# A change to a kernel

A Trainium2 kernel in raw Bass. Each change is traced through the code before it is run; then its result is given, and at the end why.

## The inputs

The reference program's inputs, by name, type and shape:

~~~text
x: float32 [16, 128, 256]
ctx_512: float32 [16, 128, 64]
L0_xattn_Wq: float32 [256, 256]
L0_xattn_Wkv_expand: float32 [512, 64]
L0_xattn_Wout: float32 [256, 256]
L0_ffn_gate_w: float32 [256, 32]
L0_ffn_w_gate: float32 [32, 256, 96]
L0_ffn_w_up: float32 [32, 256, 96]
L0_ffn_w_down: float32 [32, 96, 256]
~~~

## The kernel

This version passes the check below. Parts that the changes do not touch are left out, as marked.

~~~python
from contextlib import ExitStack
import concourse.bass as bass
from concourse import mybir
F32 = mybir.dt.float32
BF16 = mybir.dt.bfloat16
I32 = mybir.dt.int32
ALU = mybir.AluOpType
ACT = mybir.ActivationFunctionType
ET = mybir.EngineType
AX_X = mybir.AxisListType.X
P = 128
NB, D = 16, 256
NH, HD = 16, 16
SEG, DIL = 64, 2
GR = SEG // DIL
NG = P // GR
PAIRS = D // 32
LAT = 64
NE, INTER, TOPK = 32, 96, 8
# ... lines 20 to 42 left out
class Steps:
    def __init__(self, sem, names):
        self.sem, self.names = sem, names.split()
    def at(self, tile, name):
        return len(self.names) * tile + self.names.index(name) + 1
def there(tile):
    return not isinstance(tile, int) or tile >= 0
ROOT = "veps half shift seed n1 n2 n3 z c1 c2 c3 c4"
def first_token(g):
    return SEG * (g // DIL) + g % DIL
def build(nc, x, ctx_in, wq, wkv, wout, gate_w, w_gate, w_up, w_down, out):
    stack = ExitStack()
    with stack:
        def sb(name, shape, dt=F32):
            return stack.enter_context(nc.sbuf_tensor(name, shape, dt))
        def sem(name):
            return stack.enter_context(nc.semaphore(name))
        xg = [nc.dram_tensor(f"queues{h}", (XG_ROWS, XW), F32).ap() for h in range(PARTS)]
        yg = [nc.dram_tensor(f"results{h}", (Y_ROWS, D), F32).ap() for h in range(PARTS)]
        bank = [stack.enter_context(nc.psum_tensor(f"bank{i}", [P, 512], F32)) for i in range(8)]
        pA, pC, pX, pO, pW = bank[0], bank[1], bank[2], bank[3], bank[4]
# ... lines 64 to 66 left out
        x1 = sb("x1", [P, 2, D])
# ... lines 68 to 72 left out
        gw = sb("gw", [P, 2, NE])
        wqT = sb("wqT", [P, 2, D])
        woT = sb("woT", [P, 2, D])
        wkvT = sb("wkvT", [P, 2 * D])
        ident = sb("ident", [P, P])
        identb = sb("identb", [P, P], BF16)
        causal = sb("causal", [P, P], BF16)
        before = sb("before", [P, P], BF16)
        onesb = sb("onesb", [P, P], BF16)
        ones32 = sb("ones32", [P, NE])
        own = sb("own", [P, D])
        qmask = sb("qmask", [P, 2])
# ... lines 85 to 106 left out
        cT = sb("cT", [P, P])
        kP = sb("kP", [P, 2, 2, 4, P])
        vX = sb("vX", [P, 2, PAIRS, 4, HD])
        xT = sb("xT", [P, 2, 2, P])
        qS = sb("qS", [P, 2, 2, P])
# ... lines 112 to 116 left out
        rX = sb("rX", [P, NH, HD])
        rT = sb("rT", [P, 2, P])
        oT = sb("oT", [P, 2, P])
        yB = sb("yB", [P, D])
# ... lines 121 to 125 left out
        pickb = sb("pickb", [P, NE], BF16)
        seen = sb("seen", [P, NE], BF16)
# ... lines 128 to 132 left out
        posg = sb("posg", [P, NE])
# ... lines 134 to 165 left out
        tab_g = sb("tab_g", [1, PARTS, TAB + 2 * LEAD], I32)
        tab_w = sb("tab_w", [1, PARTS, TAB + 2 * LEAD], I32)
        tab_x = sb("tab_x", [1, PARTS, TAB + 2 * LEAD], I32)
        tab_d = sb("tab_d", [1, PARTS, TAB], I32)
        tab_p = sb("tab_p", [1, PARTS, NE], I32)
        tab_n = sb("tab_n", [1, PARTS], I32)
        tab_t = sb("tab_t", [1, PARTS], I32)
        tab_f = sb("tab_f", [1, 2, TAB])
        shift_y = sb("shift_y", [P, PARTS, NE])
        xt = sb("xt", [P, UN, XW])
        xtT = sb("xtT", [P, 2, 2, P])
        th = sb("th", [P, 2, INTER])
        tg = sb("tg", [P, 2, INTER])
        hg = sb("hg", [P, 2, INTER])
        hT = sb("hT", [INTER, 2, P])
        wcol = sb("wcol", [P, UN])
        ys = sb("ys", [P, UN, D])
        fin = sb("fin", [P, 2, D])
        x_in = [sem("x_in0"), sem("x_in1")]
        ctx_loaded = sem("ctx_loaded")
        small_loaded = sem("small_loaded")
# ... lines 187 to 203 stand in the diff
        peF = [{n: sem(f"peF{h}_{n}") for n in ("xT", "gu", "hT", "y")} for h in range(PARTS)]
        actF = [{n: sem(f"actF{h}_{n}") for n in ("xT", "th")} for h in range(PARTS)]
        dveF = [{n: sem(f"dveF{h}_{n}") for n in ("w", "tg", "hg", "hT", "y")} for h in range(PARTS)]
        drained = sem("drained")
        xt_free = sem("xt_free")
        poolY = Steps(sem("poolY"), "slot row eqs sum16 sum8 sum4 sum2 sum1 idx")
        dveC = Steps(sem("dveC"), f"s0 a0 s1 a1 {ROOT} y0 y1")
        scattered = [sem(f"scattered{k}") for k in range(2)]
        idle_zero = sem("idle_zero")
        pad_zero = [sem(f"pad_zero{h}") for h in range(PARTS)]
        tail_zero = [sem(f"tail_zero{h}") for h in range(PARTS)]
        results_in = [sem(f"results_in{h}") for h in range(PARTS)]
        xt_in = [[sem(f"xt_in{h}_{k}") for k in range(UN)] for h in range(PARTS)]
        y_out = [[sem(f"y_out{h}_{k}") for k in range(UN // 2)] for h in range(PARTS)]
        added = [sem(f"added{b}") for b in range(NB)]
        stored = [sem(f"stored{k}") for k in range(2)]
        gate_v = w_gate.rearrange("e (p k) i -> p e (k i)", k=2)
        up_v = w_up.rearrange("e (p k) i -> p e (k i)", k=2)
        down_v = w_down.rearrange("e i d -> i e d")
        wgu_v = wgu[:, :].rearrange("p (e g k) -> p e g k", e=NE, g=2)
        block = stack.enter_context(nc.Block())
        def three_stages(eng, step, tables):
            def at(k, par):
                if isinstance(k, int):
                    step(*(t if 0 <= t < NB else None for t in (k, k - 1, k - 2)), par)
                else:
                    step(k, k - 1, k - 2, par)
# ... lines 231 to 251 left out
        def _(sp):
# ... lines 253 to 277 left out
            for h in range(PARTS):
# ... lines 279 to 293 left out
                for t, row in zip((2, 3, 4, 5), rows_of(UN)):
                    if t >= UN:
                        sp.wait_ge(peF[h]["xT"], t - UN + 1)
# ... lines 297 to 300 left out
                with sp.Fori(0, rounds) as j:
                    rows = rows_of(j * UN + 2 * UN)
                    for u in range(UN):
                        t = j * UN + u
                        turned, written = sp.snap(t + 3), sp.snap(t + 1)
                        sp.wait_ge(peF[h]["xT"], turned)
# ... lines 307 to 323 left out
        def _(pool):
# ... lines 325 to 334 left out
            put(pool.memset, ident[:, :], 0.0)
            put(pool.memset, causal[:, :], 0.0)
            put(pool.memset, onesb[:, :], 1.0)
            put(pool.memset, ones32[:, :], 1.0)
            put(pool.memset, qmask[:, :], float(HD) ** -0.5)
# ... lines 340 to 344 left out
            put(pool.memset, seen[:, :], 0.0)
            for tab in (tab_g, tab_w, tab_x):
                put(pool.memset, tab[:, :, :], 0)
            for m in (ident,):
# ... lines 349 to 351 left out
            for g in range(NG):
                rows = slice(GR * g, GR * (g + 1))
                put(pool.memset, own_v[rows, :, g % DIL, :], 1.0)
                for k, most in ((0, HD - 1), (1, -HD)):
                    put(pool.affine_select, out=qmask[rows, k:k + 1], in_=qmask[rows, k:k + 1],
# ... lines 357 to 361 left out
                put(pool.affine_select, out=before[rows, :].rearrange("p (a b i) -> p a b i", a=2, b=2),
                                       in_=onesb[rows, :].rearrange("p (a b i) -> p a b i", a=2, b=2),
                                       compare_op=ALU.is_gt, fill=0.0, base=-first_token(g),
                                       pattern=[[SEG, 2], [1, 2], [DIL, GR]], channel_multiplier=-DIL)
            put(pool.affine_select, out=upto[:, :], in_=onesb[0:NE, 0:NE], compare_op=ALU.is_ge, fill=0.0,
                                   base=0, pattern=[[1, NE]], channel_multiplier=-1)
            put(pool.affine_select, out=under[:, :], in_=onesb[0:NE, 0:NE], compare_op=ALU.is_gt, fill=0.0,
# ... lines 369 to 374 left out
            put(pool.tensor_copy, identb[:, :], ident[:, :])
# ... lines 376 to 381 left out
            def mask_x(a, par):
# ... lines 383 to 386 left out
                if there(a - 2):
                    pool.wait_ge(peA.sem, peA.at(a - 2, "o"))
                pool.tensor_tensor(gm[:, par, :], xs[:, bass.ds(a, 1), :].rearrange("p a d -> p (a d)"),
                                   own[:, :], ALU.mult).then_inc(poolA.sem, 1)
                pool.tensor_copy(ct[:, par, 0:LAT], cs[:, bass.ds(a, 1), :].rearrange("p a d -> p (a d)")
                                 ).then_inc(poolA.sem, 1)
            def step(a, b, r, par):
                if a is not None and not (isinstance(a, int) and a == NB - 1):
                    mask_x(a + 1, 1 - par)
                if r is not None:
                    h = part[0]
                    pool.wait_ge(dveR.sem, dveR.at(r, "idx"))
                    pool.tensor_copy(xs[:, bass.ds(r, 1), :].rearrange("p r d -> p (r d)"), x2[:, par, 0:D]
                                     ).then_inc(kept, 1)
                    for k in range(TOPK):
                        pool.indirect_dma_start(
                            xg[h], bass.IndirectOffsetOnAxis(ap=xidx[:, par, k:k + 1], axis=0),
                            x2[:, par, :], None,
                            bounds_check=last_row, oob_is_err=False).then_inc(scattered[par], 16)
# ... lines 406 to 413 left out
            for h in range(PARTS):
                for b in range(START[h], START[h + 1]):
# ... lines 416 to 418 left out
                    pool.tensor_tensor(slz[:, 1, :], slz[:, 0, :], shift_y[:, h, :], ALU.add).then_inc(s, 1)
                    pool.wait_ge(s, poolY.at(b, "row"))
                    pool.tensor_tensor(eqsY[:, :, :], slz[:, 1, :].unsqueeze(1).to_broadcast([P, TOPK, NE]),
                                       eq[:, b, :, :], ALU.mult).then_inc(s, 1)
                    for n in (16, 8, 4, 2, 1):
                        pool.wait_ge(s, poolY.at(b, {16: "eqs", 8: "sum16", 4: "sum8", 2: "sum4", 1: "sum2"}[n]))
                        pool.tensor_tensor(eqsY[:, :, 0:n], eqsY[:, :, 0:n], eqsY[:, :, n:2 * n], ALU.add
                                           ).then_inc(s, 1)
                    pool.wait_ge(s, poolY.at(b, "sum1"))
                    pool.tensor_scalar(yidx[:, b, :], eqsY[:, :, 0], zrow[:, 0:1], None, ALU.add).then_inc(s, 1)
                    pool.wait_ge(s, poolY.at(b, "idx"))
            for h in range(PARTS):
                pool.wait_ge(kept, START[h + 1])
                pool.wait_ge(results_in[h], 16)
                for k in range(TOPK):
                    for b in range(START[h], START[h + 1]):
                        if k:
                            pool.wait_ge(added[b], 16 * k)
                        pool.indirect_dma_start(
                            xs[:, b, :], None, yg[h],
                            bass.IndirectOffsetOnAxis(ap=yidx[:, b, k:k + 1], axis=0),
                            bounds_check=Y_ROWS - 1, oob_is_err=True, compute_op=ALU.add
                        ).then_inc(added[b], 16)
        @block.tensor
        def _(pe):
            pe.wait_ge(consts, N_CONST)
            pe.wait_ge(small_loaded, 16 * 4)
            for m in range(2):
                for kk in range(2):
                    pe.transpose(bank[4][:, (kk * 2 + m) * P:(kk * 2 + m + 1) * P],
                                 pr[:, 0, :, :].rearrange("p a b -> p (a b)")[:, m * D + kk * P:m * D + kk * P + P],
                                 ident[:, :])
                    ins = pe.transpose(bank[5][:, (kk * 2 + m) * P:(kk * 2 + m + 1) * P],
                                 pr[:, 1, :, :].rearrange("p a b -> p (a b)")[:, m * D + kk * P:m * D + kk * P + P],
                                 ident[:, :])
            for m in range(4):
                ins = pe.transpose(bank[6][0:LAT, m * P:(m + 1) * P],
                                   prT[:, 0, :, :].rearrange("p a b -> p (a b)")[:, m * LAT:(m + 1) * LAT],
                                   ident[:, :])
            ins.then_inc(wt_ps, 1)
            pe.wait_ge(wt_sb, 3)
            def scores(b, g, par):
                m = g // 2
                pe.matmul(pS[g % 2][:, :], identb[:, :],
                          causal[:, :].unsqueeze(1).to_broadcast([P, 4, P]),
                          start=True, stop=False)
                pe.matmul(pS[g % 2][:, :], qS[:, g % 2, m, :], kP[:, par, m, :, :],
                          start=False, stop=True).then_inc(peB.sem, 1)
            def turn_probs(b, g, bank_read):
                pe.wait_ge(actB.sem, actB.at(b, f"e{g}"))
                if bank_read is not None:
                    pe.wait_ge(*bank_read)
                for q in range(4):
                    ins = pe.transpose(pT[g % 2][:, q * P:(q + 1) * P], pr[:, g % 2, q, :], ident[:, :])
                ins.then_inc(peB.sem, 1)
            def values(b, g, par):
                pe.wait_ge(actB.sem, actB.at(b, f"T{g}"))
                m, s = g // 2, g % 2
                for q in range(4):
                    ins = pe.matmul(pO[32 * q:32 * q + 32, m * P:(m + 1) * P],
                                    vX[:, par, 4 * m + q, 2 * s:2 * s + 2, :].rearrange("p a c -> p (a c)"),
                                    prT[:, s, q, :], start=(s == 0), stop=(s == 1),
                                    tile_position=(0, 32 * q))
                ins.then_inc(peB.sem, 1)
# ... lines 483 to 497 stand in the diff
                    pe.transpose(pC[:, 0:P], ct[:, par, :], ident[:, :]).then_inc(peA.sem, 1)
                    for j in range(PAIRS):
                        for g in range(NG):
                            blk32 = gT[GR * g:GR * (g + 1), j * 32:(j + 1) * 32]
                            ins = pe.matmul(pA[GR * g:GR * (g + 1), D + j * 32:D + (j + 1) * 32], blk32, blk32,
# ... lines 503 to 514 stand in the diff
                        pe.matmul(pC[:, m * P:(m + 1) * P], wkvT[:, m * P:(m + 1) * P], cT[:, :],
                                  start=True, stop=True)
# ... lines 517 to 533 stand in the diff
                            ins = pe.matmul(pA[GR * g:GR * (g + 1), j * 32:(j + 1) * 32],
                                            eAT[GR * g:GR * (g + 1), j, :],
                                            gm[GR * g:GR * (g + 1), par, j * 32:(j + 1) * 32],
# ... lines 537 to 562 stand in the diff
                    pe.wait_ge(dveB.sem, dveB.at(b, "rX"))
                    for m in range(2):
# ... lines 565 to 581 stand in the diff
                pe.matmul(pW[:, 0:NE], onesb[:, :], seen[:, :], start=True, stop=True)
                pe.matmul(pW[0:NE, NE:NE + 1], seen[:, :], onesb[:, 0:1], start=True, stop=True
                          ).then_inc(peH.sem, 1)
                pe.wait_ge(dveH.sem, dveH.at(h, "earlier"))
                pe.matmul(pW[0:NE, NE + 1:NE + 2], upto[:, :], nblkb[:, :], start=True, stop=True)
                pe.matmul(pW[:, 64:64 + NE], onesb[0:NE, :], nund[:, :], start=True, stop=True)
                pe.matmul(pW[0:1, 96:96 + NE], took[:, :], ident[0:NE, 0:NE], start=True, stop=True)
                pe.matmul(pW[0:1, 130:131], nblkb[:, :], onesb[0:NE, 0:1], start=True, stop=True
                          ).then_inc(peH.sem, 1)
                pe.wait_ge(dveH.sem, dveH.at(h, "n"))
                pe.matmul(pW[0:1, 160:160 + TAB], onesb[0:NE, 0:1], past[:, :], start=True, stop=True)
                pe.matmul(pW[0:1, 300:300 + TAB], skipb[:, :], past[:, :], start=True, stop=True
                          ).then_inc(peH.sem, 1)
                pe.wait_ge(dveH.sem, dveH.at(h, "tx"))
            three_stages(pe, step, tables)
            pe.wait_ge(experts_loaded, 16 * 3 * (NE // 8))
            for h in range(PARTS):
                rounds = pe.value_load(tab_n[0:1, h:h + 1], min_val=1, max_val=MAXB // UN)
                def block_T(t, u, j):
                    s = u % UN
                    pe.wait_ge(xt_in[h][s], 16 * (j + (u // UN + 1)))
                    if there(t - 2):
                        pe.wait_ge(actF[h]["xT"], t - 1)
                    for kk in range(2):
                        ins = pe.transpose(bank[u % 2][:, kk * P:(kk + 1) * P],
                                           xt[:, s, kk:D:2], ident[:, :])
                    ins.then_inc(peF[h]["xT"], 1)
                def gu(t, u, e):
                    pe.wait_ge(actF[h]["xT"], t + 1)
                    if there(t - 2):
                        pe.wait_ge(dveF[h]["hg"], t - 1)
                    for kk in range(2):
                        ins = pe.matmul(bank[2 + u % 2][:, 0:2 * INTER].rearrange("p (g i) -> p g i", g=2),
                                        xtT[:, u % 2, kk, :],
                                        wgu[:, bass.ds(e, 4 * INTER)].rearrange(
                                            "p (g k i) -> p g k i", g=2, k=2)[:, :, kk, :],
                                        start=(kk == 0), stop=(kk == 1))
                    ins.then_inc(peF[h]["gu"], 1)
                def turn_h(t, u):
                    pe.wait_ge(dveF[h]["hg"], t + 1)
                    pe.transpose(bank[4 + u % 2][0:INTER, 0:P], hg[:, u % 2, :], ident[:, :]
# ... lines 623 to 642 left out
        def _(act):
            act.dma_start(pr[:, 0, :, :].rearrange("p a b -> p (a b)").rearrange("p (m d) -> p m d", m=2),
                          wq.rearrange("(m p) d -> p m d", p=P)).then_inc(small_loaded, 16)
            act.dma_start(pr[:, 1, :, :].rearrange("p a b -> p (a b)").rearrange("p (m d) -> p m d", m=2),
                          wout.rearrange("(m p) d -> p m d", p=P)).then_inc(small_loaded, 16)
            act.dma_start(prT[:, 0, 0:2, :].rearrange("p a b -> p (a b)").rearrange("p (m l) -> p m l", m=4),
                          wkv.rearrange("(m p) l -> p m l", p=P)).then_inc(small_loaded, 16)
            act.dma_start(gw[:, :, :], gate_w.rearrange("(k p) e -> p k e", p=P)).then_inc(small_loaded, 16)
            act.wait_ge(consts, N_CONST)
            act.wait_ge(wt_ps, 1)
            act.copy(wqT[:, :, :].rearrange("p a b -> p (a b)"), bank[4][:, :]).then_inc(wt_sb, 1)
            act.copy(woT[:, :, :].rearrange("p a b -> p (a b)"), bank[5][:, :]).then_inc(wt_sb, 1)
            act.copy(wkvT[0:LAT, :], bank[6][0:LAT, :]).then_inc(wt_sb, 1)
            def exps(b, g):
                act.wait_ge(dveB.sem, dveB.at(b, f"m{g}"))
                for q in range(4):
                    hd = 8 * (g // 2) + 2 * q + g % 2
                    ins = act.activation(pr[:, g % 2, q, :], pS[g % 2][:, q * P:(q + 1) * P], ACT.Exp,
                                         bias=nmax[:, 4 * g + q:4 * g + q + 1], accum_out=den[:, hd:hd + 1])
                ins.then_inc(actB.sem, 1)
            def probs_T(b, g):
                act.wait_ge(peB.sem, peB.at(b, f"T{g}"))
                act.copy(prT[:, g % 2, :, :].rearrange("p a b -> p (a b)"), pT[g % 2][:, :]).then_inc(actB.sem, 1)
            def flat2(t):
# ... lines 667 to 690 stand in the diff
                        rows = slice(32 * q, 32 * q + 32)
                        act.copy(kP[rows, par, :, q, :], pC[rows, 0:D].rearrange("p (m k) -> p m k", m=2))
# ... lines 693 to 713 stand in the diff
                    act.wait_ge(dveH.sem, dveH.at(PARTS - 1, "tx"))
                rounds = act.value_load(tab_n[0:1, h:h + 1], min_val=1, max_val=MAXB // UN)
                def block_T(t, u):
                    act.wait_ge(peF[h]["xT"], t + 1)
                    if there(t - 2):
                        act.wait_ge(peF[h]["gu"], t - 1)
                    act.copy(xtT[:, u % 2, :, :].rearrange("p a b -> p (a b)"), bank[u % 2][:, 0:D]
                             ).then_inc(actF[h]["xT"], 1)
                def tanh(t, u):
                    act.wait_ge(peF[h]["gu"], t + 1)
                    if there(t - 2):
                        act.wait_ge(dveF[h]["tg"], t - 1)
                    act.activation(th[:, u % 2, :], bank[2 + u % 2][:, 0:INTER], ACT.Tanh, scale=0.5
                                   ).then_inc(actF[h]["th"], 1)
                for t in range(3):
                    block_T(t, t)
                for t in range(2):
                    tanh(t, t)
                with act.Fori(0, rounds) as j:
                    for u in range(UN):
# ... lines 734 to 737 left out
        def _(dve):
# ... lines 739 to 741 left out
            def stats(steps, t, names, i, src):
                dve.bn_stats(st6[:, i, :], src).then_inc(steps.sem, 1)
                dve.wait_ge(steps.sem, steps.at(t, names[0]))
                hold()
                dve.bn_aggr(mv[:, i, :], st6[:, i, :]).then_inc(steps.sem, 1)
            def root(steps, t, i0, i1):
# ... lines 748 to 751 left out
                dve.tensor_scalar(ve[:, n], var, EPS, None, ALU.add).then_inc(s, 1)
                dve.tensor_scalar(nh[:, n], var, EPS, -0.5, ALU.add, ALU.mult).then_inc(s, 1)
# ... lines 754 to 756 left out
                dve.tensor_scalar(ry[:, n].bitcast(I32), half[:, n], -1.0, MAGIC, ALU.mult, ALU.add).then_inc(s, 1)
                after("seed")
                dve.tensor_tensor(rt[:, n], ry[:, n], nh[:, n], ALU.mult).then_inc(s, 1)
                after("n1")
                dve.tensor_tensor(rt[:, n], rt[:, n], ry[:, n], ALU.mult).then_inc(s, 1)
                after("n2")
                dve.scalar_tensor_tensor(ry[:, n], rt[:, n], 1.5, ry[:, n], ALU.add, ALU.mult).then_inc(s, 1)
                after("n3")
                dve.tensor_scalar(rz[:, n], ry[:, n], 1.5, None, ALU.mult).then_inc(s, 1)
                dve.tensor_tensor(rt[:, n], ry[:, n], nh[:, n], ALU.mult).then_inc(s, 1)
                after("c1")
                dve.tensor_tensor(rt[:, n], rt[:, n], ry[:, n], ALU.mult).then_inc(s, 1)
                after("c2")
                dve.scalar_tensor_tensor(rt[:, n], rt[:, n], 5.0 / 3.0, rt[:, n], ALU.add, ALU.mult).then_inc(s, 1)
                after("c3")
                dve.scalar_tensor_tensor(rz[:, n], rt[:, n], 1.25, rz[:, n], ALU.add, ALU.mult).then_inc(s, 1)
                after("c4")
            def scaled(dst, src, i):
                return dve.tensor_scalar(dst, src, mv[:, i, 0:1], rz[:, i:i + 1], ALU.subtract, ALU.mult)
            def xrow(t):
                return xs[:, bass.ds(t, 1), 0:D].rearrange("p t d -> p (t d)")
            def flat2(t):
                return t[:, :, :].rearrange("p a b -> p (a b)")
            def maxes(b, g):
                dve.wait_ge(peB.sem, peB.at(b, f"S{g}"))
                dve.tensor_reduce(nmax[:, 4 * g:4 * g + 4],
                                  pS[g % 2][:, :].rearrange("p (h k) -> p h k", h=4),
                                  AX_X, ALU.max, negate=True).then_inc(dveB.sem, 1)
            def turn_x(a, par):
                dve.wait_ge(poolA.sem, poolA.at(a, "gm"))
                dve.transpose(gT[:, :], gm[:, par, :]).then_inc(dveA.sem, 1)
            def step(a, b, r, par):
                if a is not None:
                    A, s = (lambda name: dveA.at(a, name)), dveA.sem
                if b is not None:
# ... lines 792 to 801 stand in the diff
                    dve.tensor_reduce(mA[:, :], scr, AX_X, ALU.max).then_inc(s, 1)
# ... lines 803 to 810 stand in the diff
                    dve.wait_ge(s, A("sum"))
# ... lines 812 to 819 stand in the diff
                                      pA[:, 0:D].rearrange("p (j c) -> p j c", j=PAIRS),
                                      rA[:, :].unsqueeze(2).to_broadcast([P, PAIRS, 32]), ALU.mult).then_inc(s, 1)
                    dve.wait_ge(s, A("scale"))
# ... lines 823 to 834 stand in the diff
                    if a is not None:
                        scaled(x1[:, par, :], oA[:, :], 0).then_inc(dveN.sem, 1 if r is not None else 2)
                    if r is not None:
                        if there(r - 2):
                            dve.wait_ge(scattered[par], 16 * TOPK // 2 * (r - par))
                            dve.wait_ge(kept, r - 1)
                        scaled(x2[:, par, 0:D], yB[:, :], 1).then_inc(dveN.sem, 1 if a is not None else 2)
                if a is not None and not (isinstance(a, int) and a == NB - 1):
                    turn_x(a + 1, 1 - par)
                if b is not None:
                    dve.wait_ge(actB.sem, actB.at(b, "e3"))
# ... lines 846 to 854 stand in the diff
                    dve.wait_ge(t, R("clamp"))
                    hold()
                    dve.max(m8[:, :], lc[:, :]).then_inc(t, 1)
                    dve.wait_ge(t, R("m8"))
                    hold()
                    dve.match_replace(lr[:, :], m8[:, :], lc[:, :], 1.0).then_inc(t, 1)
                    dve.wait_ge(t, R("mr"))
                    dve.tensor_scalar(pick[:, :], lr[:, :], 0.5, None, ALU.is_gt).then_inc(t, 1)
                    dve.tensor_scalar(pickb[:, :], lr[:, :], 0.5, None, ALU.is_gt).then_inc(t, 1)
                    dve.wait_ge(t, R("pick"))
                    dve.tensor_tensor_scan(rk[:, :], ones32[:, :], pick[:, :], 0.0, ALU.mult, ALU.add).then_inc(t, 1)
                    dve.wait_ge(t, R("rk"))
                    dve.tensor_tensor(rk[:, :], rk[:, :], pick[:, :], ALU.mult).then_inc(t, 1)
                    dve.wait_ge(actR.sem, actR.at(r, "e"))
                    dve.scalar_tensor_tensor(ew[:, :], er[:, :], 1.0, pick[:, :], ALU.mult, ALU.mult,
# ... lines 870 to 881 stand in the diff
                    dve.tensor_tensor(posg[:, :], pos, earlier[:, :], ALU.add).then_inc(t, 1)
                    dve.wait_ge(t, R("posg"))
                    dve.tensor_scalar(fits[:, :], posg[:, :], float(CAP), None, ALU.is_lt).then_inc(t, 1)
                    dve.wait_ge(t, R("fits"))
                    dve.tensor_tensor(rank[:, :], rk[:, :], fits[:, :], ALU.mult).then_inc(t, 1)
                    dve.scalar_tensor_tensor(x2[:, par, D:XW],
                                             ew[:, :], ri[:, 0:1], fits[:, :], ALU.mult, ALU.mult).then_inc(t, 1)
                    dve.tensor_tensor(seen[:, :], seen[:, :], pickb[:, :], ALU.add).then_inc(t, 1)
                    dve.wait_ge(t, R("rank"))
                    dve.tensor_tensor(eqr, rank[:, :].unsqueeze(1).to_broadcast([P, TOPK, NE]), rankc[:, :, :],
                                      ALU.is_equal).then_inc(t, 1)
                    dve.wait_ge(t, R("eq"))
                    dve.scalar_tensor_tensor(eqs[:, :, :], sl.unsqueeze(1).to_broadcast([P, TOPK, NE]), -FAR,
                                             eqr, ALU.add, ALU.mult).then_inc(t, 1)
                    dve.wait_ge(t, R("eqs"))
                    dve.tensor_reduce(idf[:, :], eqs[:, :, :], AX_X, ALU.add).then_inc(t, 1)
                    dve.wait_ge(t, R("sum"))
                    dve.tensor_scalar(xidx[:, par, :], idf[:, :], FAR, None, ALU.add).then_inc(t, 1)
            turn_x(0, 0)
            def tables(h):
# ... lines 902 to 904 left out
                dve.tensor_scalar(room[:, :], gone[:, :], -1.0, float(CAP), ALU.mult, ALU.add).then_inc(s, 1)
# ... lines 906 to 910 left out
                dve.tensor_scalar(junk[:, :], blk128(QT), took[:, 0:1], 0.0, ALU.is_lt, ALU.add,
# ... lines 912 to 914 left out
                dve.tensor_scalar(skipb[:, :], nblk[:, :], -1.0, float(STRIDE // P), ALU.mult, ALU.add).then_inc(s, 1)
                dve.tensor_scalar(nund[:, :], under[:, :], nblk[:, 0:1], None, ALU.mult).then_inc(s, 1)
                dve.tensor_tensor(gone[:, :], gone[:, :], cnt, ALU.add).then_inc(s, 1)
                dve.tensor_tensor(earlier[:, :], earlier[:, :], pW[:, 0:NE], ALU.add).then_inc(s, 1)
                dve.memset(seen[:, :], 0.0).then_inc(s, 1)
# ... lines 920 to 923 left out
                dve.scalar_tensor_tensor(shift_y[:, h, :], pW[:, 64:64 + NE], float(P), eoff[:, :],
                                         ALU.mult, ALU.subtract).then_inc(s, 1)
                dve.tensor_tensor(tab_p[0:1, h, :], pW[0:1, 96:96 + NE], eoff[0:1, :], ALU.add).then_inc(s, 1)
                dve.tensor_scalar(tjunk[:, :], blk4(), pW[0:1, 130:131], 0.0, ALU.is_lt, ALU.add,
# ... lines 928 to 931 left out
                dve.tensor_scalar(tab_t[0:1, h:h + 1], tab_n[0:1, h:h + 1], -16.0 * UN, 16.0 * (MAXB + 1),
                                  ALU.mult, ALU.add).then_inc(s, 1)
# ... lines 934 to 936 left out
                dve.tensor_tensor(tab_f[0:1, 1, :], pW[0:1, 300:300 + TAB], blk[0:1, :], ALU.add).then_inc(s, 1)
                dve.wait_ge(s, H("fe"))
                for tab, first, times, plus in ((tab_g, LEAD, 4 * INTER, 0), (tab_w, LEAD, 1, D), (tab_d, 0, D, 0)):
                    dve.tensor_scalar(tab[0:1, h, first:first + TAB], tab_f[0:1, 0, :], float(times), float(plus),
                                      ALU.mult, ALU.add).then_inc(s, 1)
                dve.wait_ge(s, H("fx"))
                dve.tensor_scalar(tab_x[0:1, h, LEAD:LEAD + TAB], tab_f[0:1, 1, :], float(P), None, ALU.mult
# ... lines 944 to 949 left out
            for h in range(PARTS):
# ... lines 951 to 958 left out
                def gate(t, u):
                    if there(t - 2):
# ... lines 961 to 963 left out
                    dve.scalar_tensor_tensor(tg[:, u % 2, :], th[:, u % 2, :], 1.0, ps[:, 0:INTER], ALU.add, ALU.mult
                                             ).then_inc(dveF[h]["tg"], 1)
                    dve.wait_ge(dveF[h]["tg"], t + 1)
                    dve.tensor_tensor(hg[:, u % 2, :], tg[:, u % 2, :], ps[:, INTER:2 * INTER], ALU.mult
# ... lines 968 to 971 left out
                def y(t, u, j):
# ... lines 973 to 976 left out
                    dve.tensor_scalar(ys[:, u, :], bank[6 + u % 2][:, 0:D], wcol[:, u:u + 1], 0.5,
                                      ALU.mult, ALU.mult).then_inc(dveF[h]["y"], 1)
# ... lines 979 to 994 left out
                dve.wait_ge(peF[h]["xT"], rounds * UN + AHEAD)
# ... lines 996 to 1001 left out
            for c in range(NB // 2):
                for i in range(2):
                    dve.wait_ge(added[2 * c + i], 16 * TOPK)
                    stats(dveC, c, (f"s{i}",), i, xs[:, 2 * c + i, :])
# ... lines 1006 to 1027 left out
~~~

## The check

Each version is built for the chip and then run in the instruction-level simulator with its race detector on. The run must end, and the outputs must be finite and agree with the reference within bounds. A version can fail by a data race, a semaphore race, a deadlock, NaN or inf, wrong values, a read of memory that it has not written, or a refusal by the build. The simulator fills memory that was never written with NaN and refuses most reads of bytes that still belong to an earlier tile.

## Change 1, to the kernel above

~~~diff
--- before.py
+++ after.py
@@ -187,17 +187,19 @@
         experts_loaded = sem("experts_loaded")
         consts = sem("consts")
         wt_ps, wt_sb = sem("wt_ps"), sem("wt_sb")
-        peA = Steps(sem("peA"), "cT s kv o")
-        actA = Steps(sem("actA"), "cT e v")
+        peA = Steps(sem("peA"), "cT s kv o x1T q")
+        actA = Steps(sem("actA"), "cT e v q")
+        actX = Steps(sem("actX"), "xT")
         dveA = Steps(sem("dveA"), "gT max sub sum inv turn scale add stats aggr")
         poolA = Steps(sem("poolA"), "gm ct")
         kept = sem("kept")
-        peB = Steps(sem("peB"), "x1T q S0 S1 T0 S2 V0 T1 S3 V1 T2 V2 T3 V3 rT y")
-        actB = Steps(sem("actB"), "x1T q e0 e1 T0 e2 T1 e3 T2 T3 rT")
-        dveB = Steps(sem("dveB"), "m0 m1 m2 m3 inv rX oT add stats aggr")
+        peB = Steps(sem("peB"), "S0 S1 T0 S2 V0 T1 S3 V1 T2 V2 T3 V3 rT y")
+        actB = Steps(sem("actB"), "e0 e1 T0 e2 T1 e3 T2 T3 rT")
+        dveB = Steps(sem("dveB"), "m0 m1 m2 m3 inv rX oT")
+        dveY = Steps(sem("dveY"), "add stats aggr")
         dveN = Steps(sem("dveN"), ROOT + " x1 x2")
         peR = Steps(sem("peR"), "x2T lg pos")
-        actR = Steps(sem("actR"), "x2T e")
+        actR = Steps(sem("actR"), "e")
         dveR = Steps(sem("dveR"), "top clamp m8 mr pick pickb rk rk2 ew ri slot posg fits rank w seen eq eqs sum idx")
         peH = Steps(sem("peH"), "count place table")
         dveH = Steps(sem("dveH"), "room min took nblk nblkb skipb nund gone earlier reset cum past sh tp n n2 tt fe fx tg tw td tx")
@@ -483,15 +485,15 @@
             def step(a, b, r, par):
                 pb = 1 - par
                 if b is not None:
-                    pe.wait_ge(dveN.sem, dveN.at(b, "x1"))
-                    if there(b - 2):
-                        pe.wait_ge(dveR.sem, dveR.at(b - 2, "posg"))
-                    for kk in range(2):
-                        ins = pe.transpose(pX[:, kk * P:(kk + 1) * P], x1[:, pb, kk * P:(kk + 1) * P], ident[:, :])
-                    ins.then_inc(peB.sem, 1)
+                    pe.wait_ge(actA.sem, actA.at(b, "q"))
+                    scores(b, 0, pb)
+                    scores(b, 1, pb)
                 if a is not None:
                     if there(a - 1):
                         pe.wait_ge(dveA.sem, dveA.at(a - 1, "scale"))
+                    if there(a - 3):
+                        pe.wait_ge(dveR.sem, dveR.at(a - 3, "posg"))
+                    elif a > 0:
                         pe.wait_ge(actA.sem, actA.at(a - 1, "v"))
                     pe.wait_ge(poolA.sem, poolA.at(a, "ct"))
                     pe.wait_ge(dveA.sem, dveA.at(a, "gT"))
@@ -503,12 +505,8 @@
                                             start=True, stop=True, tile_position=(GR * g, GR * g))
                     ins.then_inc(peA.sem, 1)
                 if b is not None:
-                    pe.wait_ge(actB.sem, actB.at(b, "x1T"))
-                    for m in range(2):
-                        for kk in range(2):
-                            ins = pe.matmul(pX[:, m * P:(m + 1) * P], wqT[:, kk, m * P:(m + 1) * P],
-                                            xT[:, 0, kk, :], start=(kk == 0), stop=(kk == 1))
-                    ins.then_inc(peB.sem, 1)
+                    turn_probs(b, 0, None)
+                    scores(b, 2, pb)
                 if a is not None:
                     pe.wait_ge(actA.sem, actA.at(a, "cT"))
                     for m in range(2):
@@ -517,17 +515,15 @@
                     pe.matmul(pC[:, D:2 * D], cT[:, :], wkvT[:, D:2 * D], start=True, stop=True
                               ).then_inc(peA.sem, 1)
                 if b is not None:
-                    pe.wait_ge(actB.sem, actB.at(b, "q"))
-                    scores(b, 0, pb)
-                    scores(b, 1, pb)
-                    turn_probs(b, 0, None)
-                    scores(b, 2, pb)
+                    if there(b - 1):
+                        pe.wait_ge(dveY.sem, dveY.at(b - 1, "add"))
+                    values(b, 0, pb)
+                    turn_probs(b, 1, None)
+                    scores(b, 3, pb)
                 if a is not None:
                     pe.wait_ge(dveA.sem, dveA.at(a, "turn"))
                 if b is not None:
-                    if there(b - 1):
-                        pe.wait_ge(dveB.sem, dveB.at(b - 1, "add"))
-                    values(b, 0, pb)
+                    values(b, 1, pb)
                 if a is not None:
                     for j in range(PAIRS):
                         for g in range(NG):
@@ -537,26 +533,19 @@
                                             start=True, stop=True, tile_position=(GR * g, GR * g))
                     ins.then_inc(peA.sem, 1)
                 if b is not None:
-                    turn_probs(b, 1, None)
-                    scores(b, 3, pb)
-                    values(b, 1, pb)
                     turn_probs(b, 2, (actB.sem, actB.at(b, "T0")))
+                    values(b, 2, pb)
+                    turn_probs(b, 3, (actB.sem, actB.at(b, "T1")))
+                if a is not None:
+                    pe.wait_ge(dveN.sem, dveN.at(a, "x1"))
+                    for kk in range(2):
+                        ins = pe.transpose(pX[:, kk * P:(kk + 1) * P], x1[:, par, kk * P:(kk + 1) * P], ident[:, :])
+                    ins.then_inc(peA.sem, 1)
                 if r is not None:
                     pe.wait_ge(dveN.sem, dveN.at(r + 2, "x2"))
-                    if b is None:
-                        pe.wait_ge(dveR.sem, dveR.at(r - 1, "posg"))
                     for kk in range(2):
                         ins = pe.transpose(pX[:, D + kk * P:D + (kk + 1) * P], x2[:, par, kk * P:(kk + 1) * P],
                                            ident[:, :])
-                    ins.then_inc(peR.sem, 1)
-                if b is not None:
-                    values(b, 2, pb)
-                    turn_probs(b, 3, (actB.sem, actB.at(b, "T1")))
-                if r is not None:
-                    pe.wait_ge(actR.sem, actR.at(r, "x2T"))
-                    for kk in range(2):
-                        ins = pe.matmul(pX[:, 0:NE], xT[:, 1, kk, :], gw[:, kk, :],
-                                        start=(kk == 0), stop=(kk == 1))
                     ins.then_inc(peR.sem, 1)
                 if b is not None:
                     values(b, 3, pb)
@@ -565,17 +554,32 @@
                         ins = pe.transpose(pO[:, D + m * P:D + (m + 1) * P],
                                            rX[:, 8 * m:8 * m + 8, :].rearrange("p h c -> p (h c)"), ident[:, :])
                     ins.then_inc(peB.sem, 1)
+                if a is not None or r is not None:
+                    pe.wait_ge(actX.sem, actX.at(a if a is not None else r + 2, "xT"))
                 if r is not None:
-                    pe.wait_ge(dveR.sem, dveR.at(r, "pickb"))
-                    pe.matmul(pX[:, NE:2 * NE], before[:, :], pickb[:, :], start=True, stop=False)
-                    pe.matmul(pX[:, NE:2 * NE], onesb[:, :], seen[:, :], start=False, stop=True
-                              ).then_inc(peR.sem, 1)
+                    if a is not None:
+                        pe.wait_ge(actA.sem, actA.at(a, "v"))
+                    for kk in range(2):
+                        ins = pe.matmul(pC[:, 0:NE], xT[:, 1, kk, :], gw[:, kk, :],
+                                        start=(kk == 0), stop=(kk == 1))
+                    ins.then_inc(peR.sem, 1)
+                if a is not None:
+                    for m in range(2):
+                        for kk in range(2):
+                            ins = pe.matmul(pX[:, m * P:(m + 1) * P], wqT[:, kk, m * P:(m + 1) * P],
+                                            xT[:, 0, kk, :], start=(kk == 0), stop=(kk == 1))
+                    ins.then_inc(peA.sem, 1)
                 if b is not None:
                     pe.wait_ge(dveB.sem, dveB.at(b, "oT"))
                     for kk in range(2):
                         ins = pe.matmul(pO[:, D:2 * D], oT[:, kk, :], woT[:, kk, :],
                                         start=(kk == 0), stop=(kk == 1))
                     ins.then_inc(peB.sem, 1)
+                if r is not None:
+                    pe.wait_ge(dveR.sem, dveR.at(r, "pickb"))
+                    pe.matmul(pC[:, NE:2 * NE], before[:, :], pickb[:, :], start=True, stop=False)
+                    pe.matmul(pC[:, NE:2 * NE], onesb[:, :], seen[:, :], start=False, stop=True
+                              ).then_inc(peR.sem, 1)
             def tables(h):
                 pe.wait_ge(dveR.sem, dveR.at(START[h + 1] - 1, "seen"))
                 pe.wait_ge(actB.sem, actB.at(min(START[h + 1], NB - 1), "T3"))
@@ -667,24 +671,21 @@
                 return t.rearrange("p a b -> p (a b)")
             def step(a, b, r, par):
                 if b is not None:
-                    act.wait_ge(peB.sem, peB.at(b, "x1T"))
-                    act.copy(flat2(xT[:, 0, :, :]), pX[:, 0:D]).then_inc(actB.sem, 1)
+                    exps(b, 0)
                 if a is not None:
                     act.wait_ge(peA.sem, peA.at(a, "cT"))
                     act.copy(cT[:, :], pC[:, 0:P]).then_inc(actA.sem, 1)
                 if b is not None:
-                    act.wait_ge(peB.sem, peB.at(b, "q"))
-                    for s in range(2):
-                        ins = act.activation(flat2(qS[:, s, :, :]), pX[:, 0:D], ACT.Copy, scale=qmask[:, s:s + 1])
-                    ins.then_inc(actB.sem, 1)
+                    exps(b, 1)
+                    probs_T(b, 0)
                 if a is not None:
                     act.wait_ge(dveA.sem, dveA.at(a, "sub"))
                     act.activation(flat2(eA[:, :, :]), flat2(sA[:, :, :]), ACT.Exp, scale=float(HD) ** -0.5
                                    ).then_inc(actA.sem, 1)
                 if b is not None:
-                    exps(b, 0)
-                    exps(b, 1)
-                    probs_T(b, 0)
+                    exps(b, 2)
+                    probs_T(b, 1)
+                    exps(b, 3)
                 if a is not None:
                     act.wait_ge(peA.sem, peA.at(a, "kv"))
                     for q in range(4):
@@ -693,21 +694,27 @@
                     act.copy(vX[:, par, :, 0:4:3, :],
                              pC[:, D:2 * D].rearrange("p (j s c) -> p j s c", s=2, c=HD)).then_inc(actA.sem, 1)
                 if b is not None:
-                    exps(b, 2)
-                    probs_T(b, 1)
-                    exps(b, 3)
                     probs_T(b, 2)
-                if r is not None:
-                    act.wait_ge(peR.sem, peR.at(r, "x2T"))
-                    act.copy(flat2(xT[:, 1, :, :]), pX[:, D:2 * D]).then_inc(actR.sem, 1)
-                if b is not None:
                     probs_T(b, 3)
+                if a is not None or r is not None:
+                    if a is not None:
+                        act.wait_ge(peA.sem, peA.at(a, "x1T"))
+                    if r is not None:
+                        act.wait_ge(peR.sem, peR.at(r, "x2T"))
+                    n0, n1 = (0 if a is not None else 1), (2 if r is not None else 1)
+                    act.copy(xT[:, n0:n1, :, :].rearrange("p n a b -> p (n a b)"), pX[:, n0 * D:n1 * D]
+                             ).then_inc(actX.sem, 1)
+                if b is not None:
+                    act.wait_ge(peB.sem, peB.at(b, "rT"))
+                    act.copy(flat2(rT[:, :, :]), pO[:, D:2 * D]).then_inc(actB.sem, 1)
+                if a is not None:
+                    act.wait_ge(peA.sem, peA.at(a, "q"))
+                    for s in range(2):
+                        ins = act.activation(flat2(qS[:, s, :, :]), pX[:, 0:D], ACT.Copy, scale=qmask[:, s:s + 1])
+                    ins.then_inc(actA.sem, 1)
                 if r is not None:
                     act.wait_ge(dveR.sem, dveR.at(r, "clamp"))
                     act.activation(er[:, :], lc[:, :], ACT.Exp).then_inc(actR.sem, 1)
-                if b is not None:
-                    act.wait_ge(peB.sem, peB.at(b, "rT"))
-                    act.copy(flat2(rT[:, :, :]), pO[:, D:2 * D]).then_inc(actB.sem, 1)
             three_stages(act, step, lambda h: None)
             for h in range(PARTS):
                 if h == 0:
@@ -792,10 +799,15 @@
                     B, v = (lambda name: dveB.at(b, name)), dveB.sem
                 if r is not None:
                     R, t = (lambda name: dveR.at(r, name)), dveR.sem
+                if b is not None:
+                    maxes(b, 0)
+                if r is not None:
                     dve.wait_ge(peB.sem, peB.at(r, "y"))
-                    dve.tensor_tensor(yB[:, :], pO[:, D:2 * D], x1[:, par, :], ALU.add).then_inc(dveB.sem, 1)
-                    dve.wait_ge(dveB.sem, dveB.at(r, "add"))
-                    stats(dveB, r, ("stats",), 1, yB[:, :])
+                    dve.tensor_tensor(yB[:, :], pO[:, D:2 * D], x1[:, par, :], ALU.add).then_inc(dveY.sem, 1)
+                    dve.wait_ge(dveY.sem, dveY.at(r, "add"))
+                    stats(dveY, r, ("stats",), 1, yB[:, :])
+                if b is not None:
+                    maxes(b, 1)
                 if a is not None:
                     dve.wait_ge(peA.sem, peA.at(a, "s"))
                     scr = pA[:, D:2 * D].rearrange("p (j k) -> p j k", j=PAIRS)
@@ -803,8 +815,6 @@
                     dve.wait_ge(s, A("max"))
                     dve.tensor_tensor(sA[:, :, :], scr, mA[:, :].unsqueeze(2).to_broadcast([P, PAIRS, GR]),
                                       ALU.subtract).then_inc(s, 1)
-                if b is not None:
-                    maxes(b, 0)
                 if a is not None:
                     dve.wait_ge(actA.sem, actA.at(a, "e"))
                     dve.tensor_reduce(dA[:, :], eA[:, :, :], AX_X, ALU.add).then_inc(s, 1)
@@ -812,8 +822,9 @@
                     dve.reciprocal(rA[:, :], dA[:, :]).then_inc(s, 1)
                     dve.transpose(flat2(eAT), flat2(eA)).then_inc(s, 1)
                 if b is not None:
-                    maxes(b, 1)
                     maxes(b, 2)
+                if b is not None:
+                    maxes(b, 3)
                 if a is not None:
                     dve.wait_ge(peA.sem, peA.at(a, "o"))
                     dve.tensor_tensor(oA[:, :].rearrange("p (j c) -> p j c", j=PAIRS),
@@ -823,12 +834,10 @@
                     dve.tensor_tensor(oA[:, :], oA[:, :], xrow(a), ALU.add).then_inc(s, 1)
                     dve.wait_ge(s, A("add"))
                     stats(dveA, a, ("stats",), 0, oA[:, :])
-                if b is not None:
-                    maxes(b, 3)
                 if a is not None or r is not None:
                     k = a if a is not None else r + 2
                     if r is not None:
-                        dve.wait_ge(dveB.sem, dveB.at(r, "aggr"))
+                        dve.wait_ge(dveY.sem, dveY.at(r, "aggr"))
                     if a is not None:
                         dve.wait_ge(s, A("aggr"))
                     root(dveN, k, 0 if a is not None else 1, 2 if r is not None else 1)
@@ -846,9 +855,12 @@
                     dve.reciprocal(rden[:, :], den[:, :]).then_inc(v, 1)
                     dve.wait_ge(v, B("inv"))
                     dve.tensor_copy(rX[:, :, :], rden[:, :].unsqueeze(2).to_broadcast([P, NH, HD])).then_inc(v, 1)
+                if b is not None:
+                    dve.wait_ge(actB.sem, actB.at(b, "rT"))
+                    dve.tensor_tensor(flat2(oT), pO[:, 0:D], flat2(rT), ALU.mult).then_inc(v, 1)
                 if r is not None:
                     dve.wait_ge(peR.sem, peR.at(r, "lg"))
-                    lg = pX[:, 0:NE]
+                    lg = pC[:, 0:NE]
                     dve.tensor_reduce(top[:, :], lg, AX_X, ALU.max).then_inc(t, 1)
                     dve.wait_ge(t, R("top"))
                     dve.tensor_scalar(lc[:, :], lg, top[:, 0:1], LOW, ALU.subtract, ALU.max).then_inc(t, 1)
@@ -870,12 +882,9 @@
                                              accum_out=es[:, :]).then_inc(t, 1)
                     dve.wait_ge(t, R("ew"))
                     dve.reciprocal(ri[:, :], es[:, :]).then_inc(t, 1)
-                if b is not None:
-                    dve.wait_ge(actB.sem, actB.at(b, "rT"))
-                    dve.tensor_tensor(flat2(oT), pO[:, 0:D], flat2(rT), ALU.mult).then_inc(v, 1)
                 if r is not None:
                     dve.wait_ge(peR.sem, peR.at(r, "pos"))
-                    pos = pX[:, NE:2 * NE]
+                    pos = pC[:, NE:2 * NE]
                     sl = slot[:, bass.ds(r, 1), :].rearrange("p r e -> p (r e)")
                     eqr = eq[:, bass.ds(r, 1), :, :].rearrange("p r k e -> p (r k) e")
                     dve.tensor_tensor(sl, pos, eoff[:, :], ALU.add).then_inc(t, 1)
~~~

### Trace

1. Hunks in order.
 - Semaphores: `x1T q` move from peB to peA, and `q` from actB to actA. `actX` ("xT") and `dveY` ("add stats aggr") are new, and `actR` shrinks to "e".
 - PE: scores 0 and 1 open the step. The cT transpose into pC gains a wait on `posg` of a-3, else on `v` of a-1. x1T and q are made for tile a. lg and pos move from pX to pC, and pos comes after y.
 - ACT: exps and probs_T move earlier. One copy fills xT. q and er come last.
 - DVE: maxes(b,0) leads, the y addition counts on dveY, oT precedes the routing, and lg and pos are read from pC.

2. Do the counts match the names? In step k, a=k, b=k-1, r=k-2.
 - PE on peA: cT, s, kv, o, x1T, q, as listed.
 - PE on peB: S0 S1 | T0 S2 | V0 T1 S3 | V1 | T2 V2 T3 | V3 rT y, 14 names in that order.
 - ACT on actB: e0 | e1 T0 | e2 T1 e3 | T2 T3 | rT, as listed. actA: cT e v q.
 - DVE on dveB: m0 m1 m2 m3 inv rX oT. dveY: add, then two increments inside `stats`, three names.
 - actX rises once per step, k=0..17. `actX.at(a ... else r + 2)` gives k+1 in each case; at k=16, r=14 gives 17, and at k=17, 18.
 Each semaphore has one incrementing engine, so no wait can be met by a stranger's increment.

3. pX. x1T of k overwrites columns that ACT read as q(k-1). The step began with `pe.wait_ge(actA.sem, actA.at(b, "q"))`, b=k-1, so that read is over. x2T fills columns 256..511. ACT waits for both transposes before its one copy of 512 columns (one bank, xT is 2*2*128=512), so no bank conflict arises between them. q is written after actX, and ACT reads it after `peA.at(a,"q")`. At k=17, b is None: the last ACT read of pX was the copy of k=16, which PE waited for. Closed.

4. pC is the new home of lg and pos. Is it free at every write?
 - kv(a) is read by ACT up to `v`. lg is preceded by `pe.wait_ge(actA.sem, actA.at(a, "v"))`.
 - pos writes the bank while DVE may be reading lg? PE waits for `pickb`, and the last reader of lg is `clamp`, which is earlier.
 - cT(k+1) waits for `posg` of a-3 = r of the previous step, the last DVE read of pos; VectorE is a strict FIFO, so the slot read came first.
 - k=16, r=14, a None: lg has no posg wait. Does posg(13) precede it? PE waited for `dveN.at(16,"x2")`, which DVE issues after the whole of step 15. Same at k=17. The removed `if b is None` wait is covered thus.
 - a=1 and a=2 take the `elif` branch, v(0) and v(1). If a register loop began at a=2 the posg target would be 21*(-1)+14+1=-6, yet `actA.at(b,"q")` comes after v(1) in ACT's count. The order is closed without the loop bounds, which are left out.

5. Written bits. The Trainium skill's PSUM page says that a first matmul clears bits for the whole bank and written quadrants. lg's two matmuls are adjacent, kv's two column groups use one matmul each, and pos's pair is adjacent. In pO, values(b,0) now lies before turn_probs 1, which writes pT, and scores 3, which writes pS; nothing starts a group in pO before values(b,1). The sum survives. q's pairs for each m are adjacent in pX.

6. pS, pT, pr, prT. scores(b,0) and (b,1) overwrite banks read by exps(b-1,2) and (b-1,3); PE waited for e2 and e3 in turn_probs of b-1. scores(b,2) follows the e0 wait, scores(b,3) the e1 wait. exps(b,2) rewrites pr[0] after probs_T(b,0) has waited for peB T0; exps(b,3) rewrites pr[1] after T1. probs_T(b,2) rewrites prT[0] after T2, and V0 stands before T2; probs_T(b,3) after T3, with V1 before. turn_probs(b,0) reuses pT[0], whose T2(b-1) was awaited by values(b-1,2). Whichever of these shares bank 4 with pW, tables wait for T3 and end at `tx`. Closed.

7. qS has one copy. It is written for a at step k while scores(b) of the same step reads the old one. ACT waits for `peA.at(a,"q")`, which PE issues after scores(b,3). The reads of the new content wait for actA q(b). kP and vX have two parities, and `v` precedes `q` in actA. Closed.

8. xT, one copy. The next copy waits for x1T/x2T of k+1, later in PE order than lg and q of k; the page on TensorE gives matmuls in-order completion. x1[par]: DVE adds it to y for r at the start of step k, then rewrites it for a; PE's x1T read of two steps earlier is covered by DVE's wait on `peA.at(a,"s")`. x2[par]: PE's x2T(r) read precedes lg(r), which DVE awaits.

9. pO, rT, oT, rX. values(b,0) writes after dveY add(b-1), which is r's addition in the same step. rT transposes land in columns 256..511, already read. ACT reads them, DVE waits for actB rT before reading columns 0..255, so the two readers never meet in the bank. y is written after `oT`. rT(b) on ACT follows rX(b), which follows oT(b-1) in DVE order. oT's old reader, y(b-1), was awaited by the addition. den: exps(b+1,0) needs m0(b+1), after inv(b).

10. Is there a cycle in a middle step, k=8?
 - PE: S0 S1 (q(7) from step 7), cT and s. DVE: m0, addition, m1, max, sub. ACT: e0, cT, e1, T0 (PE gives it after e0), eA after sub.
 - PE: kv after cT; V0 after T0; T1 after e1; S3; then waits for `turn`, which needs eA only. DVE then m2, m3, as S2 and S3 are issued.
 - ACT: e2, T1, e3, v. PE: V1, o, T2, V2, T3. ACT T2 follows v, which needs only kv. DVE: scale after o, root, x1, x2.
 - PE: x1T, x2T, then V3 and the rX wait. ACT: T3 then the xT copy, both supplied. DVE: turn_x, inv, rX, then waits for actB rT, which ACT gives after PE's rT.
 - PE: lg, q, y (oT given), pos (pickb given). ACT: q, then er after clamp. DVE waits for er after pickb, while PE's q comes before its pickb wait. No edge returns.
 Ends: k=0 has x1T, xT, q only; k=16 and 17 lack a and skip its waits. No cycle.

11. After the loop, block_T writes banks 0 and 1. Bank 1 was last read by posg(15); PE's tables waited for `seen` of tile 15, later in DVE order. Two semaphores are added, SBUF does not grow, and all operands keep engines that may reach PSUM. Lines left out might name a moved step; none printed does.

12. Every reordered access found an ordering edge. The riskiest is lg in pC without a posg wait at k=16, closed by `pe.wait_ge(dveN.sem, dveN.at(r + 2, "x2"))`; next is the q read of pX, closed by `actA.at(b, "q")`. The forecast is that the version ends with correct values.

Verdict before the run: it passes the check (chance of passing: 88 in 100).

### Result

The version passed the check.

## Why change 1 passed

A near version failed with a data race:

~~~text
RaceCondition: Single-core race (core 0)
READ(yB) without proper synchronization with prior op WRITE(yB) which is DVE instruction #58, but this READ is only synchronized with DVE instructions through #57.
Prior Instruction I-4616 : DVE TensorTensor wait:S[peB]>=14 out=[dt.float32@yB_set:[[256, 128], [1, 256]]] in=[dt.float32@bank3_set+256:[[512, 128], [1, 256]], dt.float32@x1_set:[[512, 128], [1, 256]]] op=AluOpType.add  update:S[dveB]++1
Current Instruction I-4618 : DVE BNStats wait:S[dveB]>=8 out=[dt.float32@st6_set+6:[[12, 128], [1, 6]]] in=[dt.float32@yB_set:[[256, 128], [1, 256]]]  update:S[dveB]++1
~~~

From that version to this one:

~~~diff
--- before.py
+++ after.py
@@ -196,5 +196,6 @@
         peB = Steps(sem("peB"), "S0 S1 T0 S2 V0 T1 S3 V1 T2 V2 T3 V3 rT y")
         actB = Steps(sem("actB"), "e0 e1 T0 e2 T1 e3 T2 T3 rT")
-        dveB = Steps(sem("dveB"), "m0 m1 m2 m3 inv rX oT add stats aggr")
+        dveB = Steps(sem("dveB"), "m0 m1 m2 m3 inv rX oT")
+        dveY = Steps(sem("dveY"), "add stats aggr")
         dveN = Steps(sem("dveN"), ROOT + " x1 x2")
         peR = Steps(sem("peR"), "x2T lg pos")
@@ -516,5 +517,5 @@
                 if b is not None:
                     if there(b - 1):
-                        pe.wait_ge(dveB.sem, dveB.at(b - 1, "add"))
+                        pe.wait_ge(dveY.sem, dveY.at(b - 1, "add"))
                     values(b, 0, pb)
                     turn_probs(b, 1, None)
@@ -803,7 +804,7 @@
                 if r is not None:
                     dve.wait_ge(peB.sem, peB.at(r, "y"))
-                    dve.tensor_tensor(yB[:, :], pO[:, D:2 * D], x1[:, par, :], ALU.add).then_inc(dveB.sem, 1)
-                    dve.wait_ge(dveB.sem, dveB.at(r, "add"))
-                    stats(dveB, r, ("stats",), 1, yB[:, :])
+                    dve.tensor_tensor(yB[:, :], pO[:, D:2 * D], x1[:, par, :], ALU.add).then_inc(dveY.sem, 1)
+                    dve.wait_ge(dveY.sem, dveY.at(r, "add"))
+                    stats(dveY, r, ("stats",), 1, yB[:, :])
                 if b is not None:
                     maxes(b, 1)
@@ -837,5 +838,5 @@
                     k = a if a is not None else r + 2
                     if r is not None:
-                        dve.wait_ge(dveB.sem, dveB.at(r, "aggr"))
+                        dve.wait_ge(dveY.sem, dveY.at(r, "aggr"))
                     if a is not None:
                         dve.wait_ge(s, A("aggr"))
~~~

The weakest place is the y addition and its statistics. DVE now issues `maxes(b, 0)` before the addition for `r = b - 1`. A `Steps` target counts increments in listed order, so the listed order must equal the issue order. Here dveB carries only `m0 m1 m2 m3 inv rX oT`, and `dveY = Steps(sem("dveY"), "add stats aggr")` counts the addition apart, so `dveY.at(0, "add")` is 1 and only the addition can meet it.

The near version kept all ten names on dveB. Tile 0 gives seven increments up to `oT`, `m0` of tile 1 is the eighth, and the addition is the ninth. `dveB.at(0, "add")` is 8, so `m0` already satisfies it. This is the message's `wait:S[dveB]>=8` on BNStats I-4618, reading yB behind addition I-4616 and synchronized only through #57.

Before the change the addition came ahead of `maxes(b, 0)` and was itself the eighth.

PE's wait before `values(b, 0, pb)` had the same short target in the near version.

The deciding rule comes from the code's `at` and the message. The VectorE page adds that a same-engine read after write is not safe by queue order.

On a chip. No chip run of this version is shown, and a pass in the simulator leaves that open.

The trace in hindsight. The forecast was right. Step 2 decided it by matching the dveB and dveY names to issue order.

Its closing reason is false: "one incrementing engine, so no wait can be met by a stranger's increment". In the near version DVE alone raised dveB, yet `m0` met the wait for `add`.

Step 4's "21*(-1)+14+1=-6" is false: dveR has 20 names and `posg` is the twelfth, giving -8.

Step 5's "kv's two column groups" is false: three matmuls fill three column groups of pC.

Two smaller slips decide nothing. Step 1 lists the wait on `v` of a-1 as gained, but it stood there before the change. Step 10's "k=0 has x1T, xT, q only" leaves out cT, s, kv and o of tile 0.

Step 12 ranked lg in pC riskiest and missed the split. Steps 4, 6 and 11 touched left-out lines: loop bounds, the pS and pT banks, and unseen users of moved names. The pass settles those doubts for the simulator.

To carry over. When instructions on one engine are reordered and share a counting semaphore across tiles, recount which increment meets each target, including increments of the next tile. A single incrementing engine does not make the targets right.
